# A change to a kernel

A Trainium2 kernel in Tile. Each change is traced through the code before it is run; then its result is given, and at the end why.

## The inputs

From the reference program:

~~~python
kernel_name = 'mk_decoder_preln_d4_seqx_r8_cc23e3'
~~~

The reference program's inputs, by name, type and shape:

~~~text
x: float32 [16, 100, 128]
ctx_768: float32 [16, 1444, 96]
mask_BxS_bf1: bool [16, 100]
mask_BxS2_bf1: bool [16, 1444]
L0_attn_ln_g: float32 [128]
L0_attn_ln_b: float32 [128]
L0_attn_w_qkv: float32 [384, 128]
L0_attn_b_qkv: float32 [384]
L0_attn_w_ent: float32 [1, 128]
L0_attn_b_ent: float32 [1]
L0_attn_w_out: float32 [128, 128]
L0_attn_b_out: float32 [128]
L0_xattn_Wq: float32 [128, 1024]
L0_xattn_Wk: float32 [96, 1024]
L0_xattn_Wv: float32 [96, 1024]
L0_xattn_Wo: float32 [1024, 128]
L0_xattn_bo: float32 [128]
L0_ffn_gate_w: float32 [128, 8]
L0_ffn_gate_b: float32 [8]
L0_ffn_w1: float32 [8, 128, 512]
L0_ffn_w3: float32 [8, 128, 512]
L0_ffn_w2: float32 [8, 512, 128]
L1_attn_w_attn: float32 [384, 128]
L1_attn_w_proj: float32 [128, 128]
L1_xattn_Wq: float32 [128, 128]
L1_xattn_bq: float32 [128]
L1_xattn_Wk: float32 [128, 96]
L1_xattn_bk: float32 [128]
L1_xattn_Wv: float32 [128, 96]
L1_xattn_bv: float32 [128]
L1_ffn_gate_w: float32 [16, 128]
L1_ffn_expert_bias: float32 [16]
L1_ffn_w1: float32 [16, 64, 128]
L1_ffn_b1: float32 [16, 64]
L1_ffn_w2: float32 [16, 128, 64]
L1_ffn_b2: float32 [16, 128]
L1_ffn_w3: float32 [16, 64, 128]
L1_ffn_b3: float32 [16, 64]
L1_ffn_sw1: float32 [128, 128]
L1_ffn_sb1: float32 [128]
L1_ffn_sw2: float32 [128, 128]
L1_ffn_sb2: float32 [128]
L1_ffn_sw3: float32 [128, 128]
L1_ffn_sb3: float32 [128]
L2_attn_q1_w: float32 [128, 128]
L2_attn_q2_w: float32 [128, 128]
L2_attn_k1_w: float32 [128, 128]
L2_attn_k2_w: float32 [128, 128]
L2_attn_v_w: float32 [256, 128]
L2_attn_c_w: float32 [128, 256]
L2_attn_subln_w: float32 [16]
L2_attn_lq1: float32 [8]
L2_attn_lk1: float32 [8]
L2_attn_lq2: float32 [8]
L2_attn_lk2: float32 [8]
L2_attn_bn_gamma: float32 [128]
L2_attn_bn_beta: float32 [128]
L2_xattn_wq: float32 [128, 128]
L2_xattn_bq: float32 [128]
L2_xattn_wk: float32 [96, 128]
L2_xattn_bk: float32 [128]
L2_xattn_wv: float32 [96, 128]
L2_xattn_bv: float32 [128]
L2_xattn_wo: float32 [128, 128]
L2_xattn_bo: float32 [128]
L2_ffn_router_w: float32 [8, 128]
L2_ffn_router_b: float32 [8]
L2_ffn_w1: float32 [8, 128, 512]
L2_ffn_b1: float32 [8, 512]
L2_ffn_w2: float32 [8, 512, 128]
L2_ffn_b2: float32 [8, 128]
L2_ffn_gamma: float32 [128]
L2_ffn_beta: float32 [128]
L3_attn_Wq: float32 [128, 128]
L3_attn_bq: float32 [128]
L3_attn_Wk: float32 [128, 128]
L3_attn_bk: float32 [128]
L3_attn_Wv: float32 [128, 128]
L3_attn_bv: float32 [128]
L3_attn_Wo: float32 [128, 128]
L3_attn_bo: float32 [128]
L3_xattn_Wq: float32 [128, 128]
L3_xattn_Wk: float32 [96, 128]
L3_xattn_Wv: float32 [96, 128]
L3_xattn_W_film_in: float32 [128, 256]
L3_xattn_b_film_in: float32 [256]
L3_xattn_W_film_out: float32 [128, 256]
L3_xattn_b_film_out: float32 [256]
L3_xattn_g_norm_in: float32 [128]
L3_xattn_b_norm_in: float32 [128]
L3_xattn_g_norm_out: float32 [128]
L3_xattn_b_norm_out: float32 [128]
L3_xattn_g_ffn: float32 [128]
L3_xattn_b_ffn: float32 [128]
L3_xattn_W1: float32 [128, 512]
L3_xattn_b1: float32 [512]
L3_xattn_W2: float32 [512, 128]
L3_xattn_b2: float32 [128]
L3_xattn_log_dt: float32 [128]
L3_xattn_A_re: float32 [128, 64]
L3_xattn_A_im: float32 [128, 64]
L3_xattn_C_re: float32 [128, 64]
L3_xattn_C_im: float32 [128, 64]
L3_xattn_D_skip: float32 [128]
L3_xattn_mod_gate: float32 []
L3_ffn_wg: float32 [8, 128]
L3_ffn_bg: float32 [8]
L3_ffn_Wgate: float32 [8, 512, 128]
L3_ffn_Wup: float32 [8, 512, 128]
L3_ffn_Wdown: float32 [8, 128, 512]
~~~

## The kernel

This version passes the check below. Parts that the changes do not touch are left out, as marked.

~~~python
import math
from contextlib import ExitStack
from itertools import chain
import numpy as np
import concourse.bass as bass
import concourse.tile as tile
from concourse import bass_utils, mybir
F32 = mybir.dt.float32
U8 = mybir.dt.uint8
I32 = mybir.dt.int32
BF16 = mybir.dt.bfloat16
AF = mybir.ActivationFunctionType
ALU = mybir.AluOpType
AX = mybir.AxisListType
PSUM = bass.MemoryType.PSUM
B, S, D = 16, 100, 128
NT = B * S
G4 = 4 * S
NG = B // 4
VW = 188
CK = 1444
CD = 96
CA = CD + 1
NCH = 12
CKP = NCH * 128
NTL = (2 * NT + 8 * 127) // 128
# ... lines 27 to 34 left out
    at, n = {}, 0
    for name, a in parts:
        at[name] = (n, a.shape[axis])
# ... lines 38 to 52 left out
    cn = np.zeros((B, CKP, CA), f)
# ... lines 54 to 59 left out
    rest = tm[4 * np.arange(NG)[None, :] + np.arange(128)[:, None] // 32, 68 + np.arange(128)[:, None] % 32]
# ... lines 61 to 76 left out
    cols = [
        ("l0_g", col(i["L0_attn_ln_g"])), ("l0_b", col(i["L0_attn_ln_b"])),
        ("l0_bqk", col(i["L0_attn_b_qkv"][:256])),
        ("l1_b1", np.concatenate([col(i["L1_ffn_b1"]), col(i["L1_ffn_sb1"])], axis=1)),
        ("l1_b3", np.concatenate([col(i["L1_ffn_b3"]), col(i["L1_ffn_sb3"])], axis=1)),
        ("l2_bng", col(i["L2_attn_bn_gamma"])), ("l2_bnb", col(i["L2_attn_bn_beta"])),
# ... lines 83 to 105 left out
    e8, be = np.arange(8), np.arange(128)
# ... lines 107 to 109 left out
    same = be[:, None] % 8 == be[None, :] % 8
# ... lines 111 to 190 left out
class Decoder:
    def __init__(self, tc, ctx, ins, at, out):
        self.tc, self.nc, self.ins, self.out = tc, tc.nc, ins, out
        self.rat, self.cat, self.kat, self.wat, self.xat = at
        nc = self.nc
        cp = self.cp = ctx.enter_context(tc.tile_pool(name="const", bufs=1))
        self.fw = ctx.enter_context(tc.tile_pool(name="fw", bufs=1))
        self.X = cp.tile([S, B, D], F32, name="X")
        def room(name, rows=128):
# ... lines 200 to 203 left out
        self.cst, self.colv, self.rowv, self.wts = room("cst"), room("colv"), room("rowv", S), room("wts")
# ... lines 205 to 218 left out
        self.ident = self.k("ident")
        self.kern = None
        self.XN = cp.tile([S, B, D], F32, name="XN")
        self.XT = cp.tile([128, NT], F32, name="XT")
# ... lines 223 to 230 left out
        self.a_mv = cp.tile([S, B, 2], F32, name="a_mv")
        self.a_rs = cp.tile([S, B], F32, name="a_rs")
# ... lines 233 to 236 left out
    def c(self, n, j=0, w=1):
        a, _ = self.cat[n]
        return self.colv[:, a + j : a + j + w]
    def r(self, n):
        a, w = self.rat[n]
        return self.rowv[:, a : a + w]
    def w(self, n, lo=0, width=None):
        a, w = self.wat[n]
        return self.wts[:, a + lo : a + (w if width is None else lo + width)]
# ... lines 246 to 248 left out
    def ln(self, pool, src, dst, eps):
        nc = self.nc
        st = pool.tile([S, B, 6], F32, tag="ln_st", name="ln_st")
        mv = pool.tile([S, B, 2], F32, tag="ln_mv", name="ln_mv")
        for b in range(B):
            nc.vector.bn_stats(st[:, b, :], src[:, b, :])
            nc.vector.bn_aggr(mv[:, b, :], st[:, b, :])
        sd = pool.tile([S, B], F32, tag="ln_sd", name="ln_sd")
        nc.scalar.activation(sd, mv[:, :, 1], AF.Sqrt, bias=self.eps[eps][:S])
        rs = pool.tile([S, B], F32, tag="ln_rs", name="ln_rs")
        nc.vector.reciprocal(rs, sd)
        for b in range(B):
            eng = nc.gpsimd if b % 2 else nc.vector
            eng.tensor_scalar(dst[:, b, :], src[:, b, :], mv[:, b, 0:1], rs[:, b : b + 1], ALU.subtract, ALU.mult)
    def turn(self, psp, src, dst, scale=None, bias=None):
        nc = self.nc
        for g in range(NG):
            ps = psp.tile([128, 512], F32, tag="ps", name="ps_turn")
            for j in range(4):
                nc.tensor.transpose(ps[:, j * S : (j + 1) * S], src[:, 4 * g + j, :], self.ident[:S, :S])
            o = dst[:, g * G4 : (g + 1) * G4]
            if scale is None:
                self.copy(o, ps[:, :G4])
            else:
                nc.vector.tensor_scalar(o, ps[:, :G4], scale, bias, ALU.mult, ALU.add)
    def ahead(self, g, psp, tag="ps", pin=lambda i: i):
        nc = self.nc
        self.stats4(g, self.X, pin)
        yield
        self.norm4(g, self.X, self.XN, pin)
        yield
        ps = psp.tile([128, 512], F32, tag=tag, name="ps_turn")
        for j in range(4):
            pin(nc.tensor.transpose(ps[:, j * S : (j + 1) * S], self.XN[:, 4 * g + j, :], self.ident[:S, :S]))
        pin(self.copy(self.XT[:, g * G4 : (g + 1) * G4], ps[:, :G4]))
    def stats4(self, g, src, pin=lambda i: i, bias=1e-5, scale=None):
        nc, cols = self.nc, slice(4 * g, 4 * g + 4)
        for b in range(4 * g, 4 * g + 4):
            pin(nc.vector.bn_stats(self.a_st[:, b, :], src[:, b, :]))
            pin(nc.vector.bn_aggr(self.a_mv[:, b, :], self.a_st[:, b, :]))
        v = self.a_mv[:, cols, 1]
        if scale is not None:
            pin(nc.vector.tensor_scalar(v, v, scale, None, ALU.mult))
        self.root(self.a_rs[:, cols], v, bias, ALU.add, pin)
    def norm4(self, g, src, dst, pin=lambda i: i):
        for b in range(4 * g, 4 * g + 4):
            pin(self.nc.vector.tensor_scalar(dst[:, b, :], src[:, b, :], self.a_mv[:, b, 0:1], self.a_rs[:, b : b + 1],
                                             ALU.subtract, ALU.mult))
    def root(self, out, v, c, op, pin=lambda i: i):
        shape = list(out.shape)
        pin(self.nc.gpsimd.tensor_scalar(out, v, c, None, op))
        m = self.mhalf[: shape[0]].to_broadcast(shape) if len(shape) == 2 else self.mhalf[: shape[0]].unsqueeze(2).to_broadcast(shape)
        pin(self.nc.gpsimd.tensor_tensor(out, out, m, ALU.pow))
    def at_once(self, g, psp, tag="ps"):
        for _ in self.ahead(g, psp, tag):
            pass
    def add_rows(self, dst, row):
        self.nc.gpsimd.tensor_tensor(dst, dst, row.unsqueeze(1).to_broadcast([S, B, D]), ALU.add)
    def attn(self, pools, units, halves, mode, finish, prep):
        nc, tc = self.nc, self.tc
        wp, w1, psS, psT, psO = pools
        pin = tc.keep_in_program_order
        mm = lambda *a, **k: pin(nc.tensor.matmul(*a, **k))
        turn = lambda o, i: pin(nc.tensor.transpose(o, i, self.ident[: i.shape[0], : i.shape[0]]))
        mask = self.k("tri3" if mode == "clip" else "tri")[:S].unsqueeze(1).to_broadcast([S, 4, S])
        so = self.k("so")
        N = len(units)
        kbs, scs, pts, oss, fin = {}, {}, {}, {}, {}
        later = self.later = []
        def masked(i):
            _, k, cols, _ = units[i]
# ... lines 320 to 322 left out
        def scores(i, g):
            q, _, cols, _ = units[i]
# ... lines 325 to 352 left out
            ps = psT.tile([128, 512], F32, tag="ps", name="ps_pt")
# ... lines 354 to 363 left out
                ps = psO.tile([128, 512], F32, tag="po", name="ps_pv")
# ... lines 365 to 374 left out
            ps = psO.tile([128, 512], F32, tag="po", name="ps_so")
# ... lines 376 to 384 left out
        for _ in prep(0):
# ... lines 386 to 413 left out
    def attn_layer(self, pools, qT, kT, va, mode, wo, scale, prep):
        nc = self.nc
        wp, w1, psS, psT, psO = pools
# ... lines 417 to 421 left out
            ps = psT.tile([128, 512], F32, tag="ps", name="ps_ot")
# ... lines 423 to 426 left out
            pr = psO.tile([128, 512], F32, tag="po", name="ps_out")
# ... lines 428 to 432 left out
    def project(self, psp, g, wt, dst, bias=None, scale=1.0):
        nc, cols = self.nc, slice(g * G4, (g + 1) * G4)
        ps = psp.tile([128, 512], F32, tag="ps", name="ps_proj")
# ... lines 436 to 443 left out
        ps = psp.tile([128, 512], F32, tag="po", name="ps_v")
# ... lines 445 to 449 left out
    def attn_pools(self, st):
        tc = self.tc
        wp = st.enter_context(tc.tile_pool(name="wp", bufs=2))
        w1 = st.enter_context(tc.tile_pool(name="w1", bufs=1))
        psS = st.enter_context(tc.tile_pool(name="psS", bufs=3, space=PSUM))
        psT = st.enter_context(tc.tile_pool(name="psT", bufs=2, space=PSUM))
        psO = st.enter_context(tc.tile_pool(name="psO", bufs=3, space=PSUM))
        return wp, w1, psS, psT, psO
    def l0_attn(self):
        nc = self.nc
        with ExitStack() as st:
            wp, w1, psS, psT, psO = pools = self.attn_pools(st)
# ... lines 462 to 472 left out
            def prep(g):
                bs = slice(4 * g, 4 * g + 4)
# ... lines 475 to 477 left out
                ps = psT.tile([128, 512], F32, tag="ps", name="ps_turn")
                for j in range(4):
                    nc.tensor.transpose(ps[:, j * S : (j + 1) * S], self.XN[:, 4 * g + j, :], self.ident[:S, :S])
                nc.scalar.activation(self.XT[:, g * G4 : (g + 1) * G4], ps[:, :G4], AF.Identity, bias=self.c("l0_b"),
                                     scale=self.c("l0_g"))
# ... lines 483 to 488 left out
                ps = psO.tile([128, 512], F32, tag="po", name="ps_g")
# ... lines 490 to 509 left out
        nc.vector.tensor_reduce(s, src, AX.X, ALU.add, apply_absolute_value=True)
# ... lines 511 to 513 left out
        ps = psM.tile([128, 512], F32, tag="ps", name="ps_q")
# ... lines 515 to 529 left out
    def l1_attn(self):
        with ExitStack() as st:
            wp, w1, psS, psT, psO = pools = self.attn_pools(st)
# ... lines 533 to 541 left out
    def l2_attn(self):
        nc = self.nc
        with ExitStack() as st:
            wp, w1, psS, psT, psO = pools = self.attn_pools(st)
            XT = self.XT
# ... lines 547 to 551 left out
            room = self.fw.tile([128, 12288], F32, tag="big", name="l2_qk")
# ... lines 553 to 563 left out
                    ps = psO.tile([128, 512], F32, tag="po", name="ps_v")
# ... lines 565 to 587 left out
            ys = {}
# ... lines 589 to 612 left out
            def ended(g, mm, turn):
                bs = slice(4 * g, 4 * g + 4)
# ... lines 615 to 624 left out
                        ps = psT.tile([128, 512], F32, tag="ps", name="ps_ot")
# ... lines 626 to 630 left out
                        pr = psO.tile([128, 512], F32, tag="po", name="ps_out")
# ... lines 632 to 644 left out
    def l3_attn(self):
        nc = self.nc
        with ExitStack() as st:
            wp, w1, psS, psT, psO = pools = self.attn_pools(st)
# ... lines 649 to 655 left out
            def prep(g):
                bs = slice(4 * g, 4 * g + 4)
# ... lines 658 to 674 left out
                    ps = psT.tile([128, 512], F32, tag="ps", name="ps_turn")
# ... lines 676 to 680 left out
    def xattn_weights(self, tag, nh, d, scale, xw, psA, extra=0):
        nc, at = self.nc, self.xat[tag]
        raw = self.fw.tile([128, 12288], F32, tag="big", name=f"{tag}_raw")
        n = self.ins[tag].shape[-1]
        nc.sync.dma_start(out=raw[:d, :n], in_=self.ins[tag])
        v = {}
        for key, (a, w) in at.items():
            v[key] = raw[:d, a : a + w].rearrange("p (h e) -> p h e", h=nh)
        wqk = xw.tile([128, nh, CA], F32, name=f"{tag}_wqk")
        for h0 in range(0, nh, 5):
            m = min(5, nh - h0)
            ps = psA.tile([128, 512], F32, tag="ps", name="ps_w")
            for j in range(m):
                nc.tensor.matmul(ps[:, j * CA : (j + 1) * CA], lhsT=v["q"][:, h0 + j, :], rhs=v["k"][:, h0 + j, :],
                                 start=True, stop=True)
            nc.scalar.mul(wqk[:, h0 : h0 + m, :].rearrange("p h e -> p (h e)"), ps[:, : m * CA], scale)
        cq = xw.tile([CA, nh], F32, name=f"{tag}_cq")
        if "bq" in v:
            ps = psA.tile([128, 512], F32, tag="ps", name="ps_w")
            for h in range(nh):
                nc.tensor.matmul(ps[:CA, h : h + 1], lhsT=v["k"][:, h, :], rhs=v["bq"][:, h, :], start=True, stop=True)
            nc.vector.tensor_scalar(cq, ps[:CA, :nh], scale, None, ALU.mult)
        else:
            nc.vector.memset(cq, 0.0)
        if "o" not in v:
            return wqk, cq, None
        wvo = xw.tile([CA, nh, D + extra], F32, name=f"{tag}_wvo")
        for h0 in range(0, nh, 4):
            m = min(4, nh - h0)
            ps = psA.tile([128, 512], F32, tag="ps", name="ps_w")
            for j in range(m):
                nc.tensor.matmul(ps[:CA, j * D : (j + 1) * D], lhsT=v["v"][:, h0 + j, :], rhs=v["o"][:, h0 + j, :],
                                 start=True, stop=True)
            self.copy(wvo[:, h0 : h0 + m, :D], ps[:CA, : m * D].rearrange("p (h e) -> p h e", h=m))
        return wqk, cq, wvo
    def queries(self, b, nh, wqk, cq, wp, psA, bufs=2):
# ... lines 717 to 720 left out
            ps = psA.tile([128, 512], F32, tag="ps", name="ps_qk")
# ... lines 722 to 729 left out
    def l1_xattn(self):
        nc, tc, ins = self.nc, self.tc, self.ins
        pin = tc.keep_in_program_order
        mm = lambda *a, **k: pin(nc.tensor.matmul(*a, **k))
        turn = lambda o, i: pin(nc.tensor.transpose(o, i, self.ident[: i.shape[0], : i.shape[0]]))
        with ExitStack() as st:
            xw = st.enter_context(tc.tile_pool(name="xw", bufs=1))
            wp = st.enter_context(tc.tile_pool(name="wp", bufs=2))
            cx = st.enter_context(tc.tile_pool(name="cx", bufs=3))
            psS = st.enter_context(tc.tile_pool(name="psS", bufs=2, space=PSUM))
            psA = st.enter_context(tc.tile_pool(name="psA", bufs=2, space=PSUM))
# ... lines 741 to 744 left out
                ct = cx.tile([CA, CK], F32, tag="ct", name="ct")
                nc.sync.dma_start(out=ct[:CD], in_=ins["ctxT"][b, :CD])
                nc.sync.dma_start(out=ct[CD:CA], in_=ins["ctxT"][b, CD:CA])
                cn = cx.tile([128, NCH, CA], F32, tag="cn", name="cn", bufs=5)
# ... lines 749 to 752 left out
            wqk, cq, _ = self.xattn_weights("l1x", 1, 128, 128.0 ** -0.5, xw, psA)
# ... lines 754 to 759 left out
                ps = psA.tile([128, 512], F32, tag="ps", name="ps_o")
# ... lines 761 to 799 left out
                ps = psA.tile([128, 512], F32, tag="ps", name="ps_t")
# ... lines 801 to 824 left out
    def l0_xattn(self):
        nc, tc, ins = self.nc, self.tc, self.ins
# ... lines 827 to 829 left out
        with ExitStack() as st:
            xw = st.enter_context(tc.tile_pool(name="xw", bufs=1))
            wp = st.enter_context(tc.tile_pool(name="wp", bufs=2))
            cx = st.enter_context(tc.tile_pool(name="cx", bufs=2))
            psS = st.enter_context(tc.tile_pool(name="psS", bufs=4, space=PSUM))
            psO = st.enter_context(tc.tile_pool(name="psO", bufs=2, space=PSUM))
            psA = st.enter_context(tc.tile_pool(name="psA", bufs=2, space=PSUM))
            mm = lambda *a, **k: tc.keep_in_program_order(nc.tensor.matmul(*a, **k))
            small = lambda name: psA.tile([128, 512], F32, tag="ps", name=name)
            ctx = {}
            def fetch(b):
                ct = cx.tile([CA, CK], F32, tag="ct", name="ct")
                nc.sync.dma_start(out=ct[:CD], in_=ins["ctxT"][b, :CD])
                nc.sync.dma_start(out=ct[CD:CA], in_=ins["ctxT"][b, CD:CA])
                cn = cx.tile([128, NCH, CA], F32, tag="cn", name="cn", bufs=3)
# ... lines 845 to 847 left out
            wqk, cq, wvo = self.xattn_weights("l0x", nh, 64, 0.125, xw, psA, 1)
# ... lines 849 to 919 left out
            ahead, taps = [], self.s4d_first()
# ... lines 921 to 950 left out
    def l2_xattn(self):
        nc, tc, ins = self.nc, self.tc, self.ins
# ... lines 953 to 957 left out
        NS, LEAD = 8 * NB, 4
        with ExitStack() as st:
            xw = st.enter_context(tc.tile_pool(name="xw", bufs=1))
            wp = st.enter_context(tc.tile_pool(name="wp", bufs=2))
            cx = st.enter_context(tc.tile_pool(name="cx", bufs=2))
            psS = st.enter_context(tc.tile_pool(name="psS", bufs=3, space=PSUM))
            psT = st.enter_context(tc.tile_pool(name="psT", bufs=3, space=PSUM))
            psO = st.enter_context(tc.tile_pool(name="psO", bufs=1, space=PSUM))
# ... lines 966 to 979 left out
                ct = cts[b] = cx.tile([CA, CK], F32, tag="ct", name="ct")
# ... lines 981 to 1060 left out
            def values(b, c, pt):
                n, V = keys[c][1] - keys[c][0], Vs[b]
                for k, cols in enumerate(blocks):
                    for r in range(0, 128, 32):
                        v = 128 + 9 * (r // 32) if k else r
                        mm(O[r : r + 32, cols], lhsT=V[:n, c, v : v + 32],
                                         rhs=pt[:n, r // 32, cols], start=(c == 0 and k == 0), stop=(c == NK - 1),
                                         skip_group_check=True)
            done, pts = [], {}
            def attend(b, i, pool=psT, tag="t"):
                c, half = i // 2, 1 - i % 2
# ... lines 1072 to 1155 left out
        ps = psM.tile([128, 512], F32, tag="ps", name="ps_lg")
# ... lines 1157 to 1174 left out
    def share(self, v, ne, w1, name, eps=0.0):
# ... lines 1176 to 1207 left out
    def ffn_pools(self, st):
        tc = self.tc
        w1 = st.enter_context(tc.tile_pool(name="w1", bufs=1))
        wp = st.enter_context(tc.tile_pool(name="wp", bufs=2))
        psG = st.enter_context(tc.tile_pool(name="psG", bufs=2, space=PSUM))
        psM = st.enter_context(tc.tile_pool(name="psM", bufs=2, space=PSUM))
        psO = st.enter_context(tc.tile_pool(name="psO", bufs=2, space=PSUM))
        return w1, wp, psG, psM, psO
    def big(self, name):
        t = self.fw.tile([128, 12288], F32, tag="big", name=f"{name}_sb")
# ... lines 1218 to 1227 left out
        pn = psM.tile([128, 512], F32, tag="ps", name="ps_n")
        nc.tensor.matmul(pn[:, :S], lhsT=fs, rhs=ones, start=True, stop=True)
        pr = psM.tile([128, 512], F32, tag="ps", name="ps_r")
# ... lines 1231 to 1325 left out
    def moe(self, wt, gw, bg, on_probs, follow, taps=False):
        nc, tc = self.nc, self.tc
        ENG = (mybir.EngineType.PE, mybir.EngineType.Activation, mybir.EngineType.DVE)
        with ExitStack() as st:
            w1, wp, psG, psM, psO = self.ffn_pools(st)
            dr = st.enter_context(tc.tile_pool(name="dram", bufs=1, space=bass.MemoryType.DRAM))
# ... lines 1332 to 1338 left out
            yd = dr.tile([2 * NT + 128 * NTL, D], F32, name="yd")
# ... lines 1340 to 1348 left out
            side = iter(())
            if taps:
                side = chain(self.s4d_rest(w1, wp), self.quant(w1, psM, self.w("l1_qkv"), 384, "wq"),
# ... lines 1352 to 1357 left out
            def turned(t):
                ps = psM.tile([128, 512], F32, tag="ps", name="ps_x")
                nc.tensor.transpose(ps[:, :128], xgs.pop(t), self.ident)
                xT = wp.tile([128, 128], F32, tag="xT", name="xT")
# ... lines 1362 to 1369 left out
            def up(xT, wa, wb, v):
                pg = psG.tile([128, 512], F32, tag="pg", name="pg")
                pu = psG.tile([128, 512], F32, tag="pu", name="pu")
# ... lines 1373 to 1380 left out
            def down(t, h, v, wg):
                po = psO.tile([128, 512], F32, tag="po", name="ps_o")
# ... lines 1383 to 1412 left out
            for g in range(NG):
                x = self.X[:, 4 * g : 4 * g + 4, :]
                yy = wp.tile([S, 2, 4, D], F32, tag="yy", name="yy", bufs=4)
                for k in range(2):
                    got = (nc.scalar if k else nc.sync).dma_start(out=yy[:, k], in_=yd[k * NT + g * G4 : k * NT + (g + 1) * G4].rearrange("(b t) d -> t b d", t=S))
                    for put in puts:
                        tc.add_manual_dep(got.ins, put.ins.name, mybir.DependencyInfo(mybir.DependencyClass.Sync, mybir.DependencyReason.DATA))
# ... lines 1420 to 1423 left out
    def l1_ffn(self, wt):
        nc = self.nc
        with ExitStack() as st:
            w1, wp, psG, psM, psO = self.ffn_pools(st)
            self.add_rows(self.X, self.r("l1_sb2"))
            lg = self.logits(self.w("l1_gw"), 16, None, w1, psM)
# ... lines 1430 to 1432 left out
            sel, _ = self.top2(lg, 16, w1)
# ... lines 1434 to 1436 left out
            for g in range(NG):
                ps = psM.tile([128, 512], F32, tag="ps", name="ps_gt")
                for j in range(4):
                    nc.tensor.transpose(ps[:16, j * S : (j + 1) * S], cmb[:, 4 * g + j, :], self.ident[:S, :S])
                self.copy(gT[:, g * G4 : (g + 1) * G4], ps[:16, :G4])
            dr = st.enter_context(self.tc.tile_pool(name="dram", bufs=1, space=bass.MemoryType.DRAM))
# ... lines 1443 to 1452 left out
            def down(g, h):
                acc = psO.tile([128, 512], F32, tag="po", name="ps_o")
                for c in CHUNKS:
                    nc.tensor.matmul(acc[:, :G4], lhsT=wc[:, c, :], rhs=h[:, c, :], start=c == CHUNKS[0], stop=False)
                nc.tensor.matmul(acc[:, :G4], lhsT=self.l1_b2, rhs=gT[:, g * G4 : (g + 1) * G4], start=False, stop=True)
                y = wp.tile([128, G4], F32, tag="y", name="y")
                nc.scalar.copy(y, acc[:, :G4])
                ps = psM.tile([128, 512], F32, tag="ps", name="ps_y")
                for j in range(4):
                    nc.tensor.transpose(ps[:S, j * D : (j + 1) * D], y[:, j * S : (j + 1) * S], self.ident)
                x = self.X[:, 4 * g : 4 * g + 4, :]
                nc.vector.tensor_tensor(x, ps[:S].rearrange("p (b d) -> p b d", b=4), x, ALU.add)
                self.at_once(g, psM)
                nc.vector.bn_stats(self.bst[:, g, :], self.XT[:, g * G4 : (g + 1) * G4])
            CHUNKS, pend, shr = (8, 0, 1, 2, 3, 4, 5, 6, 7), None, {0: shares(0)}
            for g in range(NG):
                cols = slice(g * G4, (g + 1) * G4)
                if g + 1 < NG:
                    shr[g + 1] = shares(g + 1)
                h = wp.tile([128, 9, G4], F32, tag="h", name="h")
                for c in CHUNKS:
                    pg = psG.tile([128, 512], F32, tag="pg", name="pg")
                    pu = psG.tile([128, 512], F32, tag="pu", name="pu")
                    nc.tensor.matmul(pg[:, :G4], lhsT=wa[:, c * 128 : (c + 1) * 128], rhs=self.XT[:, cols],
                                     start=True, stop=True)
                    nc.tensor.matmul(pu[:, :G4], lhsT=wb[:, c * 128 : (c + 1) * 128], rhs=self.XT[:, cols],
                                     start=True, stop=True)
                    sl = wp.tile([128, G4], F32, tag="sl", name="sl")
                    nc.scalar.activation(sl, pg[:, :G4], AF.Silu, bias=self.c("l1_b1", c))
                    nc.vector.scalar_tensor_tensor(h[:, c, :], pu[:, :G4], self.c("l1_b3", c), sl, ALU.add, ALU.mult)
                    if c < 8:
                        nc.gpsimd.tensor_tensor(h[:, c, :], h[:, c, :], shr[g][:, c, :], ALU.mult)
                    if c == 1 and pend is not None:
# ... lines 1486 to 1488 left out
    def l2_ffn(self):
        nc = self.nc
        with ExitStack() as st:
            w1, wp, psG, psM, psO = self.ffn_pools(st)
            self.add_rows(self.XN, self.r("l2_b2"))
            self.add_rows(self.X, self.r("l2_beta"))
            z = w1.tile([S, B, D], F32, name="z")
            for g in range(NG):
                h = wp.tile([128, 4, G4], F32, tag="h", name="h")
                for c in range(4):
                    pg = psG.tile([128, 512], F32, tag="pg", name="pg")
                    nc.tensor.matmul(pg[:, :G4], lhsT=self.w("l2_w1", c * 128, 128),
                                     rhs=self.XT[:, g * G4 : (g + 1) * G4], start=True, stop=True)
                    nc.scalar.activation(h[:, c, :], pg[:, :G4], AF.Relu, bias=self.c("l2_b1", c))
                po = psO.tile([128, 4, 128], F32, tag="po", name="ps_o")
                for j in range(4):
                    for c in range(4):
                        nc.tensor.matmul(po[:S, j, :], lhsT=h[:, c, j * S : (j + 1) * S],
                                         rhs=self.w("l2_w2", c * 128, 128), start=(c == 0), stop=(c == 3))
                v, x, z4 = (t[:, 4 * g : 4 * g + 4, :] for t in (self.XN, self.X, z))
                nc.vector.tensor_tensor(v, po[:S], v, ALU.add)
                self.stats4(g, self.XN)
                self.norm4(g, self.XN, z)
                nc.vector.tensor_tensor(z4, z4, self.r("l2_gamma").unsqueeze(1).to_broadcast([S, 4, D]), ALU.mult)
                nc.vector.tensor_tensor(x, x, z4, ALU.add)
                self.at_once(g, psM)
    def add_affine(self, z, g, b, psM):
        nc = self.nc
        self.add_rows(self.X, self.r(b))
        for j in range(NG):
            v = z[:, 4 * j : 4 * j + 4, :]
            nc.vector.tensor_tensor(v, v, self.r(g).unsqueeze(1).to_broadcast([S, 4, D]), ALU.mult)
            x = self.X[:, 4 * j : 4 * j + 4, :]
            nc.vector.tensor_tensor(x, x, v, ALU.add)
            self.at_once(j, psM)
    def s4d_first(self):
        nc, p = self.nc, self.cp
        V, NS = nc.vector, 64
        room = p.tile([128, 9, NS], F32, name="taps")
        place = dict(a=0, th=1, ea=2, lim=3, tn=4, e1=5, e2=6, near=7, em1=8, kk=0, sn=3, cs=4, ab=5, sth=6, cm1=7, cth=0,
                     zr=3, zi=4, z1=5, den=0, ia=1)
        t = lambda n: room[:, place[n], :]
# ... lines 1531 to 1543 left out
        nc.scalar.activation(tn, lim, AF.Tanh, scale=0.5)
# ... lines 1545 to 1554 left out
        V.tensor_scalar(kk, th, 1.0 / (2.0 * math.pi), m, ALU.mult, ALU.add)
        V.tensor_scalar(kk, kk, -m, None, ALU.add)
        c1 = 6.28125
        c2 = float(np.float32(2.0 * math.pi - c1))
        c3 = 2.0 * math.pi - c1 - c2
        for cc in (c1, c2, c3):
            V.scalar_tensor_tensor(th, kk, -cc, th, ALU.mult, ALU.add)
        V.tensor_scalar(th, th, math.pi, -math.pi, ALU.min, ALU.max)
        half = p.tile([128, 1], F32, name="half")
        V.memset(half, math.pi / 2.0)
# ... lines 1565 to 1567 left out
        nc.scalar.activation(sn, th, AF.Sin, scale=0.5)
        nc.scalar.activation(cs, ab, AF.Sin, scale=-0.5, bias=half)
# ... lines 1570 to 1580 left out
        den, ia, inv = t("den"), t("ia"), room[:, 6:8, :].unsqueeze(1)
# ... lines 1582 to 1587 left out
        self.taps = zr, zi, z1, inv
        yield
    def s4d_rest(self, p, pw):
        nc, V, NS = self.nc, self.nc.vector, 64
        cre, cim = self.c("C_re", 0, NS), self.c("C_im", 0, NS)
        zr, zi, z1, inv = self.taps
        kern = self.kern = self.cp.tile([128, S], F32, name="kern")
# ... lines 1595 to 1601 left out
        def cmul(o, x, y, n):
# ... lines 1603 to 1609 left out
            V.tensor_tensor(o[0], u[0], u[1], ALU.subtract)
# ... lines 1611 to 1618 left out
        yield from cmul(at(nm, 0, 1), (one(cre), one(cim)), (one(z1), one(zi)), 1)
        yield from cmul(at(gt, 0, 1), at(nm, 0, 1), at(inv, 0, 1), 1)
        pwr = p.tile([128, 6, 2, NS], F32, name="pwr")
        sq = lambda o, x: cmul(at(pwr, o, 1), x, x, 1)
        yield from sq(0, at(bt, 1, 1))
        yield from cmul(at(bt, 2, 2), at(bt, 0, 2), all_of(at(pwr, 0, 1), 2), 2)
        yield from sq(1, at(pwr, 0, 1))
        yield from cmul(at(bt, 4, 4), at(bt, 0, 4), all_of(at(pwr, 1, 1), 4), 4)
        yield from sq(2, at(pwr, 1, 1))
        yield from cmul(at(bt, 8, 2), at(bt, 0, 2), all_of(at(pwr, 2, 1), 2), 2)
        yield from cmul(at(pwr, 3, 1), at(bt, 9, 1), at(bt, 1, 1), 1)
        yield from cmul(at(gt, 1, 1), at(gt, 0, 1), at(pwr, 3, 1), 1)
        yield from sq(4, at(pwr, 3, 1))
        yield from cmul(at(gt, 2, 2), at(gt, 0, 2), all_of(at(pwr, 4, 1), 2), 2)
        yield from sq(5, at(pwr, 4, 1))
        yield from cmul(at(gt, 4, 4), at(gt, 0, 4), all_of(at(pwr, 5, 1), 4), 4)
        yield from sq(0, at(pwr, 5, 1))
        yield from cmul(at(gt, 8, 2), at(gt, 0, 2), all_of(at(pwr, 0, 1), 2), 2)
        V.tensor_scalar(gt[:, :, 0, :], gt[:, :, 0, :], 2.0, None, ALU.mult)
        V.tensor_scalar(gt[:, :, 1, :], gt[:, :, 1, :], -2.0, None, ALU.mult)
        yield
        for i in range(10):
            for j in (0, 5):
                pr = pw.tile([128, 5, 2 * NS], F32, tag="pr", name="pr")
                g = gt[:, i].rearrange("p r n -> p (r n)").unsqueeze(1).to_broadcast([128, 5, 2 * NS])
# ... lines 1644 to 1650 stand in the diff
            xw = st.enter_context(tc.tile_pool(name="xw", bufs=1))
            wp = st.enter_context(tc.tile_pool(name="wp", bufs=2))
            cx = st.enter_context(tc.tile_pool(name="cx", bufs=2))
# ... lines 1654 to 1661 stand in the diff
            tmr = xw.tile([128, NU * B + NG], F32, name="tmr")
# ... lines 1663 to 1673 stand in the diff
                cnt = xw.tile([128, NUN], F32, name="cnt")
            def fetch(b):
                ct = cx.tile([CA, CK], F32, tag="ct", name="ct", bufs=5)
                nc.sync.dma_start(out=ct[:CD], in_=ins["ctxT"][b, :CD])
                vm = cx.tile([CA, CK], U8, tag="vm", name="vm", bufs=1)
                nc.sync.dma_start(out=vm[CD:CA], in_=ins["vmask"][b : b + 1])
                nc.gpsimd.tensor_scalar(ct[CD:CA], vm[CD:CA], -1.0, BIG, ALU.add, ALU.mult)
                ctx[b] = ct
            def keys(b):
                cn = cx.tile([128, NCH, CA], F32, tag="cn", name="cn", bufs=1)
                nc.sync.dma_start(out=cn, in_=ins["ctxn"][b])
                return cn
            def scores(g, b, u):
                ps = psS.tile([128, CKP], F32, tag="s", name="ps_s")
                rest = [(j, 4 * g + j) for j in range(4)] if b is None else [(None, b)]
                for n0 in range(0, CK, 512):
                    n1 = min(n0 + 512, CK)
                    for j, bb in rest:
                        q = qks[bb].rearrange("p h q -> p (h q)")
                        if j is None:
                            o, q = ps[:, n0:n1], q[:, 128 * u : 128 * u + 128]
                        else:
                            o, q = ps[32 * j : 32 * j + 32, n0:n1], q[:, 4 * S - 32 :]
                        nc.tensor.matmul(o, lhsT=q, rhs=ctx[bb][:, n0:n1], start=True, stop=True)
# ... lines 1698 to 1702 left out
            def candidates(s, ex, i):
# ... lines 1704 to 1706 left out
                m8 = big[:, i]
                for k, (n0, n1) in enumerate(SEG):
                    pin(nc.vector.max(cd[:, k, :], s[:, n0:n1]))
                yield wk, m8, nm
                fl = cd.rearrange("p a b -> p (a b)")
                for j in range(4):
                    pin(nc.vector.max(m8[:, j, :], fl))
                    if j == 0:
                        nc.scalar.mul(nm, m8[:, 0, 0:1], -1.0)
                        nc.scalar.activation(ex[:, :CK], s, AF.Exp, bias=nm)
                    if j < 3:
                        pin(nc.vector.match_replace(fl, m8[:, j, :], fl, MARK))
                pin(nc.vector.tensor_scalar(wk, s, m8[:, 3, 7:8], None, ALU.is_ge))
                yield wk, m8, nm
            def kept_exponents(ex, wk, m8, nm, i):
                e8 = wp.tile([128, 32], F32, tag="e8", name="e8")
                sm = wp.tile([128, 1], F32, tag="sm", name="sm")
                nc.scalar.activation(e8, m8.rearrange("p a b -> p (a b)"), AF.Exp, bias=nm, accum_out=sm)
                nc.gpsimd.tensor_tensor(ex[:, :CK], ex[:, :CK], wk, ALU.mult)
                nc.scalar.activation(wk, wk, AF.Identity, accum_out=cnt[:, i : i + 1])
                return sm
            def largest(s, ex):
# ... lines 1729 to 1732 left out
                for j in range(4):
                    pin(nc.vector.max(m8[:, j, :], cur))
                    if j == 0:
                        nc.scalar.mul(nm, m8[:, 0, 0:1], -1.0)
                        nc.scalar.activation(ex[:, :CK], s, AF.Exp, bias=nm)
# ... lines 1738 to 1740 left out
            def exponents(ex, wk, m8, nm):
                e8 = wp.tile([128, 32], F32, tag="e8", name="e8")
                sm = wp.tile([128, 1], F32, tag="sm", name="sm")
                nc.scalar.activation(e8, m8.rearrange("p a b -> p (a b)"), AF.Exp, bias=nm, accum_out=sm)
                nc.scalar.activation(wk, wk, AF.Exp, bias=nm)
                nc.gpsimd.tensor_tensor(ex[:, :CK], ex[:, :CK], wk, ALU.subtract)
# ... lines 1747 to 1755 left out
            def gather(b, ex, rw, r0, r1, first, last):
                if first:
                    acc[b] = psT.tile([128, 3, 512], F32, tag="m", name="ps_m")
                for c in range(NCH):
                    nc.tensor.matmul(acc[b][:, c // 4, (c % 4) * S : (c % 4 + 1) * S], lhsT=ex[r0:r1, c * 128 : (c + 1) * 128],
                                     rhs=rw[r0:r1], start=first and c % 4 == 0, stop=last, skip_group_check=True)
            def mean(b, cn):
                pt = wp.tile([128, NCH, S], F32, tag="pt", name="pt", bufs=1)
                nc.scalar.copy(pt.rearrange("p (g c) q -> p g (c q)", g=3), acc.pop(b)[:, :, : 4 * S])
                pc = psA.tile([128, 512], F32, tag="ps", name="ps_c")
                for c in range(NCH):
                    nc.tensor.matmul(pc[:CD, :S], lhsT=cn[:, c, :CD], rhs=pt[:, c, :],
                                     start=(c == 0), stop=(c == NCH - 1))
                cc = wp.tile([CD, S], F32, tag="cc", name="cc")
                nc.scalar.copy(cc, pc[:CD, :S])
                pd = psA.tile([128, 512], F32, tag="ps", name="ps_ct")
                nc.tensor.matmul(pd[:, :S], lhsT=self.l3x_v, rhs=cc, start=True, stop=True)
                nc.scalar.copy(CT[:, b * S : (b + 1) * S], pd[:, :S])
            units = []
            for g in range(NG):
                units.append((g, None, NU))
# ... lines 1777 to 1780 left out
            def begin(i):
                g, b, u = units[i]
                if b is None:
                    for bb in range(4 * g, 4 * g + 4):
                        qks[bb] = self.queries(bb, 4, wqk, cq, wp, psA, 5)
                return scores(g, b, u)
            def gathered(i, ex, sm, m8):
                g, b, u = units[i]
                tm = tmr[:, NU * B + g : NU * B + g + 1] if b is None else tmr[:, NU * b + u : NU * b + u + 1]
                rw = weights(sm, m8, tm, u)
                yield
                if b is None:
                    left[g] = ex, rw
                    return
                gather(b, ex, rw, 0, 128, u == 0, False)
                if u == NU - 1:
                    j = b % 4
                    gather(b, *left[b // 4], 32 * j, 32 * j + 32, False, True)
                    mean(b, cns.pop(b))
            N, rest = len(units), iter(())
            s = kept(begin(0))
            for i, (g, b, u) in enumerate(units):
                ex = EX[2 + g % 2] if b is None else EX[nx % 2]
                if b is not None:
                    nx += 1
                    if u == 1:
                        cns[b] = keys(b)
                    if u == NU - 1 and b + 4 < B:
                        fetch(b + 4)
                for j, (wk, m8, nm) in enumerate(candidates(s, ex, i) if fast else largest(s, ex)):
                    if j == 0:
                        next(rest, None)
                        if i + 1 < N:
                            ps = begin(i + 1)
                        next(rest, None)
                        if i + 1 < N:
# ... lines 1817 to 1823 stand in the diff
                nc.vector.tensor_scalar(sure, big[:, :, 3, 7], -0.5 * BIG, None, ALU.is_gt)
                nc.vector.scalar_tensor_tensor(sure, cnt, 32.0, sure, ALU.not_equal, ALU.mult)
                bad = xw.tile([128, 1], F32, name="bad")
                nc.vector.tensor_reduce(bad, sure, AX.X, ALU.max)
                po = psA.tile([128, 512], F32, tag="ps", name="ps_odd")
                one = xw.tile([128, 1], F32, name="one")
                nc.gpsimd.memset(one, 1.0)
                nc.tensor.matmul(po[:1, :1], lhsT=bad, rhs=one, start=True, stop=True)
                nc.vector.tensor_copy(odd, po[:1, :1])
    def l3_xattn(self):
        nc, tc, ins = self.nc, self.tc, self.ins
        with ExitStack() as outer:
            lp = outer.enter_context(tc.tile_pool(name="lp", bufs=1))
# ... lines 1837 to 1907 stand in the diff
        if 1 in layers:
            self.l0_xattn()
        if 2 in layers:
            self.moe(self.big("l0f"), self.w("l0_gw"), self.r("l0_bg"), True, True, taps=True)
        if 3 in layers:
            self.l1_attn()
        if 4 in layers:
            self.l1_xattn()
        if 5 in layers:
            self.l1_ffn(self.big("l1f"))
        if 6 in layers:
            self.l2_attn()
        if 7 in layers:
            self.l2_xattn()
        if 8 in layers:
            self.l2_ffn()
        if 9 in layers:
            self.l3_attn()
        if 10 in layers:
            self.l3_xattn()
        if 11 in layers:
            self.moe(self.big("l3f"), self.w("l3_gw"), self.r("l3_bg"), False, False)
        for g in range(NG):
            b = slice(4 * g, 4 * g + 4)
            self.nc.sync.dma_start(out=self.out[:, b, :], in_=self.X[:, b, :])
def build(arrays, at, layers=range(12)):
    import concourse.bacc as bacc
    nc = bacc.Bacc("TRN2", target_bir_lowering=False, num_devices=1)
    ins = {
# ... lines 1937 to 1939 left out
    out = nc.dram_tensor("out_x", (S, B, D), F32, kind="ExternalOutput").ap()
    with tile.TileContext(nc) as tc, ExitStack() as ctx:
        Decoder(tc, ctx, ins, at, out).run(layers)
# ... lines 1943 to 1948 left out
~~~

## The check

Each version is built for the chip and then run in the instruction-level simulator with its race detector on. The run must end, and the outputs must be finite and agree with the reference within bounds. A version can fail by a data race, a semaphore race, a deadlock, NaN or inf, wrong values, a read of memory that it has not written, or a refusal by the build. The simulator fills memory that was never written with NaN and refuses most reads of bytes that still belong to an earlier tile. Tile gives a tile its slot at its first write; tiles of one tag take their slots in the order in which the code first writes them, while other ready work may be reordered; a deadlock over slots is found when the kernel is built.

## Change 1, to the kernel above

~~~diff
--- before.py
+++ after.py
@@ -1644,7 +1644,7 @@
                 V.tensor_tensor(pr, bt[:, j : j + 5].rearrange("p j r n -> p j (r n)"), g, ALU.mult)
                 V.tensor_reduce(kern[:, 10 * i + j : 10 * i + j + 5], pr, AX.X, ALU.add)
                 yield
-    def l3_means(self, CT, odd):
+    def l3_means(self, CT, odd, room, wqk, cq, aside=None):
         nc, tc, ins = self.nc, self.tc, self.ins
         fast = odd is not None
         with ExitStack() as st:
@@ -1654,8 +1654,6 @@
             psS = st.enter_context(tc.tile_pool(name="psS", bufs=1, space=PSUM))
             psT = st.enter_context(tc.tile_pool(name="psT", bufs=1, space=PSUM))
             psA = st.enter_context(tc.tile_pool(name="psA", bufs=2, space=PSUM))
-            wqk, cq, _ = self.xattn_weights("l3x", 4, 32, 1.0 / math.sqrt(32.0), xw, psA)
-            nc.vector.memset(cq[CD:CA, :], 1.0)
             NU = 3
             t8 = xw.tile([128, NU * B + NG], U8, name="tmr8")
             nc.sync.dma_start(out=t8, in_=ins["tmr"])
@@ -1663,11 +1661,11 @@
             nc.vector.tensor_copy(tmr, t8)
             nc.vector.tensor_scalar(tmr, tmr, 0.25, None, ALU.mult)
             sel = self.k("tok").rearrange("p (u q) -> p u q", u=NU + 1)
-            room = self.fw.tile([128, 12288], F32, tag="big", name="l3x_ex")
             EX = [room[:, CKP * j : CKP * (j + 1)] for j in range(4)]
             for t in EX:
                 nc.gpsimd.memset(t[:, CK:], 0.0)
             ctx, qks, acc, pin = {}, {}, {}, tc.keep_in_program_order
+            side = aside(xw, psA) if aside else iter(())
             NUN = NG + NU * B
             if fast:
                 big = xw.tile([128, NUN, 4, 8], F32, name="big")
@@ -1817,7 +1815,9 @@
                             s = kept(ps)
                 sm = kept_exponents(ex, wk, m8, nm, i) if fast else exponents(ex, wk, m8, nm)
                 rest = gathered(i, ex, sm, m8)
-            for _ in rest:
+                if i > 2:
+                    next(side, None)
+            for _ in chain(rest, side):
                 pass
             if fast:
                 sure = xw.tile([128, NUN], F32, name="sure")
@@ -1837,71 +1837,146 @@
             CT = lp.tile([128, NT], F32, name="CT")
             kern = self.kern
             odd = lp.tile([1, 1], I32, name="odd")
-            self.l3_means(CT, odd)
+            with tc.tile_pool(name="psA", bufs=2, space=PSUM) as psA:
+                wqk, cq, _ = self.xattn_weights("l3x", 4, 32, 1.0 / math.sqrt(32.0), lp, psA)
+                nc.vector.memset(cq[CD:CA, :], 1.0)
+            x1 = lp.tile([128, B, S], F32, name="x1")
+            ed = lp.tile([S, B], F32, name="ed")
+            nc.vector.tensor_tensor(ed, self.a_rs, self.a_rs, ALU.mult)
+            nc.vector.tensor_tensor(ed, ed, self.a_mv[:, :, 1], ALU.mult)
+            self.root(ed, ed, 1e-5, ALU.add)
+            mg = lp.tile([128, 1], F32, name="mg")
+            a, _ = self.rat["mg"]
+            nc.sync.dma_start(out=mg, in_=ins["rowv"][:, a : a + 1].to_broadcast([128, 1]))
+            fsb = {}
+            for bname in ("fi", "fo"):
+                t = fsb[bname] = lp.tile([128, 2], F32, name=f"{bname}_sb")
+                nc.vector.tensor_scalar(t, self.c(bname, 0, 2), mg, None, ALU.mult)
+                nc.vector.tensor_scalar(t[:, 0:1], t[:, 0:1], 1.0, None, ALU.add)
+            nc.vector.tensor_tensor(kern[:, 0:1], kern[:, 0:1], self.c("D"), ALU.add)
+            self.add_rows(self.X, self.r("l3x_bo"))
+            room = self.fw.tile([128, 12288], F32, tag="big", name="l3x_ex")
+            TP = 38
+            taps = room[:, 4 * CKP : 4 * CKP + 128 * TP].rearrange("p (l m) -> p l m", m=128)
+            def aside(dp, psp):
+                for g in range(NG):
+                    x0 = dp.tile([S, 4, D], F32, tag="x0", name="x0")
+                    for j in range(4):
+                        b = 4 * g + j
+                        nc.gpsimd.tensor_scalar(x0[:, j, :], self.XN[:, b, :], ed[:, b : b + 1], None, ALU.mult)
+                        yield
+                    ps = psp.tile([128, 512], F32, tag="ps", name="ps_turn")
+                    for j in range(4):
+                        nc.tensor.transpose(ps[:, j * S : (j + 1) * S], x0[:, j, :], self.ident[:S, :S])
+                    nc.scalar.activation(x1[:, 4 * g : 4 * g + 4, :].rearrange("p b t -> p (b t)"), ps[:, :G4],
+                                         AF.Identity, bias=self.c("b_in"), scale=self.c("g_in"))
+                    yield
+                for l in range(TP):
+                    nc.scalar.activation(taps[:, l, :], self.ident, AF.Identity, scale=kern[:, l : l + 1])
+                    if l % 2:
+                        yield
+            self.l3_means(CT, odd, room, wqk, cq, aside)
             v = nc.values_load(odd[0:1, 0:1], min_val=0, max_val=128, skip_runtime_bounds_check_because="a count of 128 rows")
             with tc.If(v > 0):
-                self.l3_means(CT, None)
+                self.l3_means(CT, None, room, wqk, cq)
             with ExitStack() as st:
                 w1, wp, psG, psM, psO = self.ffn_pools(st)
-                fl = lambda a: a.rearrange("p b t -> p (b t)")
+                xt = self.XN
                 x0 = w1.tile([S, B, D], F32, name="x0")
-                self.ln(w1, self.XN, x0, 1e-5)
-                x1 = w1.tile([128, B, S], F32, name="x1")
-                self.turn(psM, x0, fl(x1), self.c("g_in"), self.c("b_in"))
-                mg = w1.tile([128, 1], F32, name="mg")
-                a, _ = self.rat["mg"]
-                nc.sync.dma_start(out=mg, in_=ins["rowv"][:, a : a + 1].to_broadcast([128, 1]))
-                def film(wname, bname, v):
-                    sb = w1.tile([128, 2], F32, name=f"{bname}_sb")
-                    nc.vector.tensor_scalar(sb, self.c(bname, 0, 2), mg, None, ALU.mult)
-                    nc.vector.tensor_scalar(sb[:, 0:1], sb[:, 0:1], 1.0, None, ALU.add)
-                    for g in range(NG):
-                        cols = slice(g * G4, (g + 1) * G4)
-                        m = []
-                        for j, tg in enumerate(("pg", "pu")):
-                            ps = psG.tile([128, 512], F32, tag=tg, name="ps_f")
-                            nc.tensor.matmul(ps[:, :G4], lhsT=self.w(wname, 128 * j, 128), rhs=CT[:, cols],
-                                             start=True, stop=True)
-                            s = wp.tile([128, G4], F32, tag=f"fm{j}", name="fm")
-                            nc.scalar.activation(s, ps[:, :G4], AF.Identity, scale=mg, bias=sb[:, j : j + 1])
-                            m.append(s)
-                        nc.gpsimd.tensor_tensor(v[:, cols], v[:, cols], m[0], ALU.mult)
-                        nc.gpsimd.tensor_tensor(v[:, cols], v[:, cols], m[1], ALU.add)
-                film("l3x_fi", "fi", fl(x1))
-                k0 = w1.tile([128, 1], F32, name="k0")
-                nc.vector.tensor_tensor(k0, kern[:, 0:1], self.c("D"), ALU.add)
-                y = w1.tile([128, B, S], F32, name="y")
-                nc.vector.tensor_scalar(y, x1, k0, None, ALU.mult)
-                for l in range(1, S):
-                    nc.vector.scalar_tensor_tensor(y[:, :, l:], x1[:, :, : S - l], kern[:, l : l + 1], y[:, :, l:],
-                                                   ALU.mult, ALU.add)
-                film("l3x_fo", "fo", fl(y))
-                xt = self.XN
-                for g in range(NG):
-                    ps = psM.tile([128, 512], F32, tag="ps", name="ps_y")
+                yd = w1.tile([128, B, S], F32, name="yd")
+                nc.gpsimd.memset(yd[:, :, :TP], 0.0)
+                def film(g, wname, bname, v):
+                    m = []
+                    for j, tg in enumerate(("pg", "pu")):
+                        ps = psG.tile([128, 512], F32, tag=tg, name="ps_f")
+                        nc.tensor.matmul(ps[:, :G4], lhsT=self.w(wname, 128 * j, 128), rhs=CT[:, g * G4 : (g + 1) * G4],
+                                         start=True, stop=True)
+                        t = wp.tile([128, G4], F32, tag=f"fm{j}", name="fm")
+                        nc.scalar.activation(t, ps[:, :G4], AF.Identity, scale=mg, bias=fsb[bname][:, j : j + 1])
+                        m.append(t)
+                    nc.gpsimd.tensor_tensor(v, v, m[0], ALU.mult)
+                    nc.gpsimd.tensor_tensor(v, v, m[1], ALU.add)
+                def last_taps(half):
+                    bs = slice(8 * half, 8 * half + 8)
+                    for l in range(TP, S):
+                        o, i = yd[:, bs, l:], x1[:, bs, : S - l]
+                        if l == TP:
+                            nc.vector.tensor_scalar(o, i, kern[:, l : l + 1], None, ALU.mult)
+                        else:
+                            nc.vector.scalar_tensor_tensor(o, i, kern[:, l : l + 1], o, ALU.mult, ALU.add)
+                        if l % 4 == 3:
+                            yield
+                def first_taps(g):
+                    v = x1[:, 4 * g : 4 * g + 4, :]
+                    acc = psO.tile([128, 512], F32, tag="po", name="ps_y")
+                    o = acc[:, :G4].rearrange("p (b t) -> p b t", b=4)
+                    for l in range(TP):
+                        nc.tensor.matmul(o[:, :, l:], lhsT=taps[:, l, :], rhs=v[:, :, : S - l], start=l == 0, stop=l == TP - 1,
+                                         skip_group_check=True)
+                        if l % 5 == 4:
+                            yield
+                    y = ys[g] = wp.tile([128, G4], F32, tag="y4", name="y4")
+                    nc.vector.tensor_tensor(y, acc[:, :G4], yd[:, 4 * g : 4 * g + 4, :].rearrange("p b t -> p (b t)"), ALU.add)
+                    yield
+                def following(g):
+                    y, bs = ys.pop(g), slice(4 * g, 4 * g + 4)
+                    v = xt[:, bs, :]
+                    film(g, "l3x_fo", "fo", y)
+                    yield
+                    ps = psM.tile([128, 512], F32, tag="ps", name="ps_yt")
                     for j in range(4):
-                        nc.tensor.transpose(ps[:S, j * D : (j + 1) * D], y[:, 4 * g + j, :], self.ident)
-                    v = xt[:, 4 * g : 4 * g + 4, :]
+                        nc.tensor.transpose(ps[:S, j * D : (j + 1) * D], y[:, j * S : (j + 1) * S], self.ident)
                     nc.vector.tensor_tensor(v, ps[:S].rearrange("p (b d) -> p b d", b=4), v, ALU.add)
-                self.ln(w1, xt, x0, 1e-5)
-                self.turn(psM, x0, self.XT, self.c("g_ffn"), self.c("b_ffn"))
-                self.add_rows(xt, self.r("l3x_b2"))
-                for g in range(NG):
+                    self.stats4(g, xt)
+                    yield
+                    self.norm4(g, xt, x0)
+                    nc.gpsimd.tensor_tensor(v, v, self.r("l3x_b2").unsqueeze(1).to_broadcast([S, 4, D]), ALU.add)
+                    yield
+                    ps = psM.tile([128, 512], F32, tag="ps", name="ps_turn")
+                    for j in range(4):
+                        nc.tensor.transpose(ps[:, j * S : (j + 1) * S], x0[:, 4 * g + j, :], self.ident[:S, :S])
+                    xT = self.XT[:, g * G4 : (g + 1) * G4]
+                    nc.scalar.activation(xT, ps[:, :G4], AF.Identity, bias=self.c("b_ffn"), scale=self.c("g_ffn"))
+                    yield
                     h = wp.tile([128, 4, G4], F32, tag="h", name="h")
                     for c in range(4):
                         pg = psG.tile([128, 512], F32, tag="pg", name="pg")
-                        nc.tensor.matmul(pg[:, :G4], lhsT=self.w("l3x_w1", c * 128, 128),
-                                         rhs=self.XT[:, g * G4 : (g + 1) * G4], start=True, stop=True)
+                        nc.tensor.matmul(pg[:, :G4], lhsT=self.w("l3x_w1", c * 128, 128), rhs=xT, start=True, stop=True)
                         nc.scalar.activation(h[:, c, :], pg[:, :G4], AF.Gelu, bias=self.c("l3x_b1", c))
+                    yield
                     po = psO.tile([128, 4, 128], F32, tag="po", name="ps_o")
                     for j in range(4):
                         for c in range(4):
                             nc.tensor.matmul(po[:S, j, :], lhsT=h[:, c, j * S : (j + 1) * S],
                                              rhs=self.w("l3x_w2", c * 128, 128), start=(c == 0), stop=(c == 3))
-                    v = xt[:, 4 * g : 4 * g + 4, :]
                     nc.vector.tensor_tensor(v, po[:S], v, ALU.add)
-                self.ln(w1, xt, x0, 1e-5)
-                self.add_affine(x0, "l3x_go", "l3x_bo", psM)
+                    self.stats4(g, xt)
+                    yield
+                    self.norm4(g, xt, x0)
+                    z = x0[:, bs, :]
+                    nc.gpsimd.tensor_tensor(z, z, self.r("l3x_go").unsqueeze(1).to_broadcast([S, 4, D]), ALU.mult)
+                    yield
+                    x = self.X[:, bs, :]
+                    nc.vector.tensor_tensor(x, x, z, ALU.add)
+                    yield from self.ahead(g, psM)
+                    yield
+                ys = {}
+                for g in range(NG):
+                    film(g, "l3x_fi", "fi", x1[:, 4 * g : 4 * g + 4, :].rearrange("p b t -> p (b t)"))
+                    if g == 1:
+                        for _ in last_taps(0):
+                            pass
+                rest, behind = last_taps(1), []
+                for g in range(NG):
+                    for _ in first_taps(g):
+                        next(rest, None)
+                        for p in behind:
+                            next(p, None)
+                    for _ in rest if g == 1 else ():
+                        pass
+                    behind.append(following(g))
+                while behind:
+                    behind = [p for p in behind if next(p, 0) is None]
     def run(self, layers):
         if 0 in layers:
             self.l0_attn()
~~~

### Trace

1. The diff, in its own order:
   - `l3_means` takes `room, wqk, cq, aside`. Its own `xattn_weights`, the `cq` memset and the `fw` tile "l3x_ex" go.
   - `side = aside(xw, psA)` is stepped once per unit for `i > 2` and drained by `chain(rest, side)`.
   - `l3_xattn` gets a short PSUM pool `psA` and `lp` tiles `x1`, `ed`, `mg`, `fi_sb`, `fo_sb`, and changes `kern[:, 0:1]` and `X` early.
   - `taps` is a view of `room`. `aside` fills `x1` and `taps`.
   - The tail becomes the generators `last_taps`, `first_taps` and `following`, using `yd`, `x0`, `y4`, `h` and PSUM tags ps, pg, pu, po.

2. Bounds of `room`. `EX` uses 4 × 1536 = 6144 columns. `taps` runs from 6144 to 6144 + 128·38 = 11008, below 12288. Both are fp32 and disjoint. `TP = 38` gives l = 0..37, ending at column 11008.

3. Tag "big" has bufs=1 in `fw`. Does the new `room` wait on something that never ends? `{tag}_raw` is read only inside `xattn_weights`, by its matmuls, which all stand before the first write of `room` (`memset(t[:, CK:])`). `room` is last read by `first_taps(3)`; `self.big("l3f")` comes after `l3_xattn` returns. The chain goes forward only.

4. PSUM banks. The short pool takes 2 and closes. Inside `l3_means`: psS has 1536 fp32 = 3 banks, psT 3 × 512 = 3, psA 2, total 8. The tail: psG two tags × 2 = 4, psM 2, psO 2, total 8. Both fit.

5. `ed` replaces a LayerNorm of `XN`. `norm4` gives `(x - mean) * rs`, with mean 0 and variance `var * rs²`. The code forms `a_rs * a_rs * a_mv[:, :, 1]`, then `root(..., 1e-5, ALU.add)` gives (v + 1e-5)^-0.5. `x0 = XN * ed` therefore equals the old normalisation except for a rounding-sized mean. This needs `a_mv` and `a_rs` to hold the statistics that made `XN`. `ahead` writes all of them together; the end of `l3_attn` is left out. `ed` is computed before `following` calls `stats4` again.

6. `aside` trips. Per g: 4 gpsimd writes, one transpose step, 5 yields; 20 for four groups. Then 38 activations with 19 yields, 39 in all. Units are NG + 3·16 = 52, so stepping from i = 3 gives 49 chances, and the chain drains any remainder. At g = 0 all four `x0[:, j, :]` are written before the four transposes; each [100,128] goes to [128,100] at columns j·100. At g = 3 the target is `x1[:, 12:16, :]`. Its `x0` tag has one slot, released by transposes written before the next group's first write.

7. Can psA tag "ps" with 2 slots deadlock against the pinned Vector stream? `ps_turn` is written and read in one step by PE and ScalarE; `pc` and `pd` in `mean` are likewise consumed in place. No holder spans a yield, so code order gives each slot a release ahead of its next user.

8. The fallback `tc.If(v > 0)` calls `l3_means` without `aside`. It rewrites EX and CT and reads `wqk`, `cq`, XT. `taps` lies past column 6144 and the printed code names only `EX` there. `x1` and `taps` are complete from the unconditional call, so the branch does not decide whether they exist.

9. `kern[:, 0:1] += D` stands before `aside` reads `kern[:, l : l + 1]`. `taps[:, 0]` is then (kern0 + D) · I, the old `k0`. As lhsT a diagonal is its own transpose, so each matmul yields `kern[d, l] * x1[d, b, t]` at t + l. Taps 38..99 use `kern` directly on VectorE. Each tap appears once.

10. `first_taps` accumulation. At l = 0, `start` is true and `o[:, :, 0:]` covers all 400 columns, so every later column has its bit set. At l = 1 it writes 4 × 99 columns and adds. At l = 37 it writes 4 × 63 with stop. Only this group uses the bank, because each "po" tile fills a bank. The Trainium skill (PSUM) says a matmul without `first_mm` adds where the bit is set, that `last_mm` changes nothing, and that a synchronised read is allowed. Columns below 37 are therefore valid sums although stop did not cover them.

11. `yd` bytes. `memset(yd[:, :, :TP], 0.0)` fills 0..37; l == 38 writes 38..99 with `tensor_scalar`; l = 39..99 accumulate from their own offset. At l = 99, one column reads `x1[:, bs, :1]`. Nothing in `yd` is read before being written.

12. Is `last_taps` done before its consumers? `last_taps(0)` runs after `film` of groups 0 and 1, exactly batches 0..7. `last_taps(1)` starts after all four films. It yields at 39, 43, ..., 99, 16 times. `first_taps` yields at l = 4, 9, ..., 34 (7) plus one, 8 per group; at g = 1 `for _ in rest` finishes it. `first_taps(2)` then reads batches 8..11 complete. No x1 slice is modified after its taps begin.

13. Tag "po", two slots, with `acc` open across yields. `following(g)` writes its `po` at its sixth step, so the order is acc0, acc1, po0, acc2, po1, acc3, po2, po3. When po0 arrives, acc1 is open and acc0 was closed by its `tensor_tensor`. For acc2, acc1 is finished; po1 follows po0's reader. At most one `acc` and one `po` are live: no cycle, even with strict rotation of slots.

14. `ys`, `y4`, `h`. y4(0) is written at the eighth step of `first_taps(0)`, read in the first two steps of `following(0)`; y4(1) comes at the end of g = 1 and y4(2) later still. `h` is filled at step 5 and read at step 6. `fm0` and `fm1` are consumed immediately. The final loop keeps a generator while it yields None and drops it at 0.

15. XN is both residual and the target of `ahead`. Within g the order is: add y, stats, norm to x0, add b2, add FFN, stats, norm, z, X, then `ahead` overwrites XN and XT of the same g. The FFN read of `xT` is earlier. Other groups touch different columns. Bias `l3x_bo` is added to X before, and nothing printed in `l3_means` reads X.

16. Operands. GpSimd works on SBUF only here; each VectorE add has one PSUM input; matmul widths are at most 400 fp32; activation scale and bias are [128,1].

17. Space. `l3_means` grows by `x1` 6400 B and `x0` 2048 B per partition, while `wqk` merely moves. The tail trades `y` for `yd`, adds `y4` at 3200 B, and drops the full `ln` tiles. Constant-pool widths are left out, so no total can be formed.

18. The riskiest new access is the `acc` read beside `yd`, closed by the full-width l = 0 start and by `for _ in rest`. The remaining exposure is the unprinted statistics at the end of `l3_attn` and the SBUF total. The forecast is that it passes.

Verdict before the run: it passes the check (chance of passing: 80 in 100).

### Result

The version passed the check.

## Why change 1 passed

A near version deadlocked:

~~~text
DeadlockException: Deadlock detected!
Tile l3x_raw_33071 (needed by I-33072, InstDMACopy from kernel.py::685) is waiting for a slot of tag 'big' of pool 'fw' (bufs=1); all of that tag's slots are held by l3x_ex_28317.
Tile cn_33375 (needed by I-33376, InstDMACopy from kernel.py::1684) is waiting for a slot of tag 'cn' (without tag= or offset=, a tile's tag is its name) of pool 'cx' (bufs=1); all of that tag's slots are held by cn_33209.
[cut]
~~~

From that version to this one (the hunks that bear on the fault; one other is left out):

~~~diff
--- before.py
+++ after.py
@@ -1645,5 +1645,5 @@
                 V.tensor_reduce(kern[:, 10 * i + j : 10 * i + j + 5], pr, AX.X, ALU.add)
                 yield
-    def l3_means(self, CT, odd, room, aside=None):
+    def l3_means(self, CT, odd, room, wqk, cq, aside=None):
         nc, tc, ins = self.nc, self.tc, self.ins
         fast = odd is not None
@@ -1655,6 +1655,4 @@
             psT = st.enter_context(tc.tile_pool(name="psT", bufs=1, space=PSUM))
             psA = st.enter_context(tc.tile_pool(name="psA", bufs=2, space=PSUM))
-            wqk, cq, _ = self.xattn_weights("l3x", 4, 32, 1.0 / math.sqrt(32.0), xw, psA)
-            nc.vector.memset(cq[CD:CA, :], 1.0)
             NU = 3
             t8 = xw.tile([128, NU * B + NG], U8, name="tmr8")
@@ -1840,8 +1838,12 @@
             kern = self.kern
             odd = lp.tile([1, 1], I32, name="odd")
+            with tc.tile_pool(name="psA", bufs=2, space=PSUM) as psA:
+                wqk, cq, _ = self.xattn_weights("l3x", 4, 32, 1.0 / math.sqrt(32.0), lp, psA)
+                nc.vector.memset(cq[CD:CA, :], 1.0)
             x1 = lp.tile([128, B, S], F32, name="x1")
             ed = lp.tile([S, B], F32, name="ed")
-            nc.vector.tensor_scalar(ed, self.a_mv[:, :, 1], 1.0 + 1e-5, None, ALU.mult)
-            self.root(ed, ed, 1e-10, ALU.add)
+            nc.vector.tensor_tensor(ed, self.a_rs, self.a_rs, ALU.mult)
+            nc.vector.tensor_tensor(ed, ed, self.a_mv[:, :, 1], ALU.mult)
+            self.root(ed, ed, 1e-5, ALU.add)
             mg = lp.tile([128, 1], F32, name="mg")
             a, _ = self.rat["mg"]
@@ -1875,8 +1876,8 @@
                     if l % 2:
                         yield
-            self.l3_means(CT, odd, room, aside)
+            self.l3_means(CT, odd, room, wqk, cq, aside)
             v = nc.values_load(odd[0:1, 0:1], min_val=0, max_val=128, skip_runtime_bounds_check_because="a count of 128 rows")
             with tc.If(v > 0):
-                self.l3_means(CT, None, room)
+                self.l3_means(CT, None, room, wqk, cq)
             with ExitStack() as st:
                 w1, wp, psG, psM, psO = self.ffn_pools(st)
~~~

The easiest place to break is tag "big" of pool `fw`, with one slot. `room` ("l3x_ex") gets it at its first write, `nc.gpsimd.memset(t[:, CK:], 0.0)`, and keeps it until `first_taps` reads `taps` after both `l3_means` calls. `xattn_weights` writes `{tag}_raw` into the same tag. The passing version calls it once, before that memset, and places `wqk` and `cq` in `lp`, so the fallback under `tc.If(v > 0)` needs no second raw tile.

The near version called it inside `l3_means`. In the first call raw came before the first write of `room`, so it fitted. In the fallback `room` already held the slot: `l3x_raw_33071` waits while `l3x_ex_28317` holds "big". The distance between the two ids fits the second call. That a slot is given at the first write comes from the check's text. That it stays held while later readers remain is read from the message together with the code.

The `cn_33375` wait is likely a knock-on: the queries need the blocked weights, and `cn_33209` cannot be released before they run. The message does not say so.

The original kernel also called `xattn_weights` in both passes. There "l3x_ex" was allocated inside each pass and not read after it, which freed the slot.

On a chip. No chip run of this version is shown, and a pass in the simulator leaves that open.

The trace in hindsight. Step 3 decided it: all reads of raw precede the first write of `room`. Step 8 adds that the fallback takes `wqk` and `cq` ready-made, though neither step names the second call as the place of danger, and step 18 ranks the `acc` read higher. Step 16 is false in "each VectorE add has one PSUM input": `nc.vector.tensor_tensor(x, x, z, ALU.add)` has none; the true statement is at most one. Steps 5 (end of `l3_attn`), 7 (`queries`) and 17 (SBUF total) rested on left-out lines. The pass settles for the simulator that the space fits, that these slots do not deadlock and that the statistics agree within the bounds.

To carry over. When a tile of a one-slot tag is made to outlive a function that is called twice, check every call, the conditional one included, for another tile of that tag first written while the long-lived tile still has later readers.
